# A change to a kernel

A Trainium2 kernel in raw Bass. Each change is traced through the code before it is run; then its result is given, and at the end why.

## The inputs

From the reference program:

~~~python
kernel_name = 'mk_gnn_ffn_d1_gnn_r32_2bf8f6'
~~~

The reference program's inputs, by name, type and shape:

~~~text
x: float32 [50000, 768]
src: int32 [25000]
dst: int32 [25000]
L0_gnn_W: float32 [64, 64]
L0_gnn_attn_l: float32 [1, 12, 64]
L0_gnn_attn_r: float32 [1, 12, 64]
L0_gnn_W_res: float32 [64, 64]
L0_ffn_moe0_W1: float32 [768, 96]
L0_ffn_moe0_b1: float32 [96]
L0_ffn_moe0_W2: float32 [96, 768]
L0_ffn_moe0_b2: float32 [768]
L0_ffn_A1_W: float32 [5, 768, 96]
L0_ffn_A1_b: float32 [5, 96]
L0_ffn_A2_W: float32 [5, 96, 768]
L0_ffn_A2_b: float32 [5, 768]
L0_ffn_G_W: float32 [6, 768, 2]
L0_ffn_mids: int32 [64]
~~~

## The kernel

This version passes the check below. Parts that the changes do not touch are left out, as marked.

~~~python
import numpy as np
import concourse.bass as bass
from concourse import mybir
from contextlib import ExitStack
N_NODES = 50000
N_EDGES = 25000
D = 768
HEADS = 12
DH = D // HEADS
HID = 96
NCLS = 6
NEXP = 5
P = 128
NC = D // P
HC = P // DH
PAIR = 2
U = 28
XR = 14
GR = 7
NT = -(-N_NODES // (P * U)) * U
NQ = NT // PAIR
NP = NT * P
G = 7
BODY = 2 * G
EC = -(-N_EDGES // (P * BODY)) * BODY
NG = EC // G
NB = EC // BODY
EP = EC * P
HG = G * HEADS
EH = EC // 2
FTW = P + HC
PAD_NODE = NP - 1
NO_ROW = 1 << 20
BIG = 1e30
EPS = 1e-5
N_MEMSETS = 10
SLOPE = 0.2
L_NORM = 8
L_FT = 9
L_E = 10
L_SUM = 20
L_AGG = 21
L_BASE = 3
L_RES = 4
L_Y = 5
L_SQ = 6
L_N2 = 9
L_T2 = 10
L_UP = 11
L_DOWN = 14
L_OUT = 15
L_XT = 3
L_ST = 20
GT0 = [[0, 1, 0, 0, 1, 0], [0, 1, 0, 0, 0, 1], [0, 0, 1, 0, 1, 0],
       [0, 0, 1, 0, 0, 1], [0, 0, 0, 1, 1, 0], [0, 0, 0, 1, 0, 1]]
PAIRS = [[(j - 1, k - 1) for j in range(1, 6) for k in range(1, 6) if j != k and g[j] and g[k]] for g in GT0]
def turns(eng, n, drain):
    yield 0
    yield 1
    with eng.Fori(2, n) as b:
        yield b
    for b in range(drain):
        yield n + b
def settle(eng):
    eng.nop(nofuse=True)
def exists(t, n):
    return not isinstance(t, int) or 0 <= t < n
def at_least(eng, sem, value):
    if not isinstance(value, int) or value > 0:
        eng.wait_ge(sem, value)
def gnn_ffn_kernel(nc, x, x_cols, edges, dst_next, dst_prev, dst_ends, chunk_base, sel_heads,
# ... lines 72 to 74 left out
    i32 = mybir.dt.int32
    ALU = mybir.AluOpType
    ACT = mybir.ActivationFunctionType
    AX = mybir.AxisListType
    ds = bass.ds
    with ExitStack() as ctx:
        def sb(name, shape, dt=f32):
            return ctx.enter_context(nc.sbuf_tensor(name, shape, dt))
        def sem(name):
            return ctx.enter_context(nc.semaphore(name))
        agg_d = nc.dram_tensor("agg_scratch", [EP, D], f32).ap()
        tab_d = nc.dram_tensor("tab_scratch", [HG, NG, 4], f32).ap()
        row_d = nc.dram_tensor("row_scratch", [NP, 1], i32).ap()
        cls_d = nc.dram_tensor("cls_scratch", [NCLS, D], f32).ap()
        arena = sb("arena", [P, 42920])
        def part(lo, *shape, rows=P):
            size = 1
            for s in shape:
                size *= s
            flat = arena[0:rows, lo:lo + size]
            if len(shape) == 2:
                return flat.rearrange("p (a b) -> p a b", b=shape[1])
            if len(shape) == 3:
                return flat.rearrange("p (a b c) -> p a b c", b=shape[1], c=shape[2])
            return flat
# ... lines 100 to 117 left out
        row_i = part(16128, 2, EC).bitcast(i32)
        row_f = part(16520, 2, EC)
        eq_f = part(16912, EC)
        sel_sb = part(17108, D, rows=HEADS)
        tb = part(17876, EC, 4, rows=HEADS)
        link = part(18660, EC, rows=HEADS)
        g_f = part(18856, EC, rows=HEADS)
        coef_b = part(19052, 2, 4, EC)
        fix_t = part(20620, 2, EC)
        chain_d = part(21012, 2, EC)
        chain_o = part(21504, 2, EC + 1)
        chain_m = part(21900, 2, EC)
        o_last = part(22292, 2, D, rows=EH)
        o_first = part(23828, 2, D, rows=EH)
        fix_rows = part(25364, 2, D, rows=EH)
        pens = part(34216, 2, EC, rows=HEADS)
        m_run = part(34608, EC + 1, rows=HEADS)
        t_run = part(34806, EC + 1, rows=HEADS)
        gap = part(35004, 4, EC, rows=HEADS)
        coef = part(35788, 4, EC, rows=HEADS)
# ... lines 138 to 144 left out
        ident = sb("ident", [P, P])
# ... lines 146 to 150 left out
        ones = sb("ones", [P, P])
# ... lines 152 to 161 left out
        e_all = sb("e_all", [P, EC + G, 4], i32)
        e_slot = sb("e_slot", [P, 2, G, 4], i32)
        dstbf = sb("dstbf", [P, EC])
# ... lines 165 to 182 left out
        tab = sb("tab", [HG, NG, 4])
        cb_sb = sb("cb_sb", [EH, 2])
        idx_f = sb("idx_f", [EH, 2])
        idx_i = sb("idx_i", [EH, 2], i32)
# ... lines 187 to 201 left out
        ps = ctx.enter_context(nc.psum_tensor("ps", [P, 8, 512], f32))
        def pair(n):
            return ps[:, 2 * n:2 * n + 2, :].rearrange("p a b -> p (a b)")[:, 0:D]
# ... lines 205 to 215 left out
        d_rowinit = sem("d_rowinit")
        s_eqf = sem("s_eqf")
        s_cnt = sem("s_cnt")
        s_idx = sem("s_idx")
# ... lines 220 to 222 left out
        d_scat = [sem(f"d_scat{u}") for u in range(2)]
        s_bn = sem("s_bn")
        s_ag = sem("s_ag")
# ... lines 226 to 234 left out
        s_txd = sem("s_txd")
# ... lines 236 to 239 left out
        s_ecol = sem("s_ecol")
# ... lines 241 to 251 left out
        s_tab = sem("s_tab")
# ... lines 253 to 258 left out
        s_eo = sem("s_eo")
        d_agg = [sem(f"d_agg{u}") for u in range(G)]
        d_tab = sem("d_tab")
        l_tab = sem("l_tab")
        d_last = sem("d_last")
        d_first = sem("d_first")
        s_gap = sem("s_gap")
        s_gexp = sem("s_gexp")
        s_coef = sem("s_coef")
        s_ftr = sem("s_ftr")
        s_cfe = sem("s_cfe")
        s_fixt = sem("s_fixt")
        s_ftb = sem("s_ftb")
        s_frow = sem("s_frow")
        d_fix = sem("d_fix")
        l_fix = sem("l_fix")
# ... lines 275 to 317 left out
        NCONST = 10
        VW = 2 * HEADS + 2
        OFF = 2 * HEADS
        block = ctx.enter_context(nc.Block())
        @block.sync
        def _(sp):
            sp.dma_start(ident[:], eye).then_inc(l_const, 16)
            sp.dma_start(w_dup[:, 0:DH], w_gnn).then_inc(l_const, 16)
            sp.dma_start(w_dup[:, DH:P], w_gnn).then_inc(l_const, 16)
            sp.dma_start(attn_sb[:], attn).then_inc(l_const, 16)
            sp.dma_start(wgv[:, :, 0:P], w_gnn_bd[:, None, :].to_broadcast([P, NC, P])).then_inc(l_const, 16)
            sp.dma_start(wr_bd[:], w_res_bd).then_inc(l_const, 16)
            sp.dma_start(w1_sb[:], w1.rearrange("(c p) h -> p c h", p=P)).then_inc(l_const, 16)
# ... lines 331 to 334 left out
            sp.dma_start(a1b_sb[:], a1b).then_inc(l_cls, 16)
            sp.dma_start(cb_sb[:], chunk_base).then_inc(l_fix, 16)
            sp.wait_ge(s_rowinit, 1)
            sp.dma_start(row_d.rearrange("(p n) o -> p (n o)", p=P), row_init).then_inc(d_rowinit, 16)
            for b in turns(sp, NB, 2):
                for i in range(BODY):
                    co_ = BODY * b + i - L_AGG
                    if exists(co_, EC):
                        v = (i - L_AGG) % G
                        sp.wait_ge(s_eo, co_ + 1)
                        sp.dma_start(agg_v[ds(co_, 1)].rearrange("a p d -> p (a d)"), agg_ring[:, v, :])\
                            .then_inc(d_agg[v], 16)
            sp.wait_ge(s_ecol, EC)
            sp.wait_ge(s_txd, EC)
            sp.wait_ge(s_ag, 2 * EC)
            sp.dma_start(row_i, dst_ends.rearrange("(o n) e -> o n e", o=1).to_broadcast([P, 2, EC])).then_inc(l_fix, 16)
            sp.dma_start(sel_sb, sel_heads).then_inc(l_fix, 16)
            sp.wait_ge(s_tab, NG)
            sp.dma_start(tab_d, tab[:]).then_inc(d_tab, 16)
            sp.wait_ge(d_tab, 16)
            for k in range(G):
                sp.dma_start(tb.rearrange("h (g k) n -> h g k n", k=G)[:, :, k, :],
                             tab_d[k * HEADS:(k + 1) * HEADS]).then_inc(l_tab, 16)
            for u in range(G):
                sp.wait_ge(d_agg[u], 16 * (EC // G))
            sp.dma_start(o_last, tail_v[:, :, P - 1, :]).then_inc(d_last, 16)
            for u in range(2):
                sp.wait_ge(d_scat[u], 16 * (EC // 2))
# ... lines 363 to 412 left out
        def _(pool):
            pool.wait_ge(d_rowinit, 16)
            for b in turns(pool, NB, 1):
                for i in range(BODY):
                    c = BODY * b + i
                    k = i % G
                    if exists(c, EC):
# ... lines 420 to 425 left out
                        pool.indirect_dma_start(xs_ring[:, i, :], None, x,
                                                bass.IndirectOffsetOnAxis(e_slot[:, e, k, 0:1], 0)).then_inc(d_ge[i], 16)
                        pool.indirect_dma_start(xd_ring[:, i, :], None, x,
                                                bass.IndirectOffsetOnAxis(e_slot[:, e, k, 1:2], 0)).then_inc(d_ge[i], 16)
                        pool.indirect_dma_start(row_d, bass.IndirectOffsetOnAxis(e_slot[:, e, k, 2:3], 0),
                                                e_slot[:, e, k, 3:4], None, bounds_check=NP - 1, oob_is_err=False)\
                            .then_inc(d_scat[e], 16)
# ... lines 433 to 438 left out
            for u in range(G):
                pool.wait_ge(d_agg[u], 16 * (EC // G))
            pool.wait_ge(s_idx, 1)
            for n in range(2):
                pool.indirect_dma_start(o_first[:, n, :], None, agg_d,
                                        bass.IndirectOffsetOnAxis(idx_i[:, n:n + 1], 0)).then_inc(d_first, 16)
            pool.wait_ge(s_frow, NC)
            pool.wait_ge(d_last, 16)
            pool.wait_ge(d_first, 32)
            for n in range(2):
                pool.indirect_dma_start(agg_d, bass.IndirectOffsetOnAxis(idx_i[:, n:n + 1], 0),
                                        fix_rows[:, n, :], None).then_inc(d_fix, 16)
            pool.wait_ge(d_fix, 32)
            for b in turns(pool, NT // U, 1):
                for u in range(U):
# ... lines 454 to 467 left out
                    if exists(ty, NT):
# ... lines 469 to 474 left out
                        pool.tensor_scalar(n2[:, v % 2, :], y_ring[:, v, :], nm_n[:, w, k:k + 1],
                                           r_n[:, w, PAIR + k:PAIR + k + 1], ALU.add, ALU.mult).then_inc(s_n2, 1)
                    if exists(tb_, NT):
                        v = (u - L_BASE) % XR
                        g = (u - L_BASE) % GR
                        pool.wait_ge(d_x[v // PAIR], 32 * (2 * b + (u - L_BASE) // XR + 1))
                        pool.wait_ge(s_base, tb_ + 1)
                        settle(pool)
                        pool.indirect_dma_start(g_ring[:, g, :], None, agg_d,
                                                bass.IndirectOffsetOnAxis(nrow[:, v:v + 1], 0),
                                                bounds_check=EP - 1, oob_is_err=False).then_inc(d_g[g], 16)
                    q = b * (U // PAIR) + u // PAIR
                    if u % PAIR == 0 and exists(q - 1, NQ + 3):
# ... lines 488 to 492 left out
        def _(act):
            act.dma_start(e_all[:], edges).then_inc(l_edges, 16)
            act.dma_start(dstp, dst_prev).then_inc(l_edges, 16)
            act.dma_start(dstn, dst_next).then_inc(l_edges, 16)
# ... lines 497 to 527 left out
            act.wait_ge(s_gap, 1)
            nc.scalar.activation(gap, gap, ACT.Exp).then_inc(s_gexp, 1)
            for j in range(NC):
                w = j % 2
                act.wait_ge(s_ftr, j + 1)
                at_least(act, s_fixt, j - 1)
                nc.scalar.activation(coef_b[:, w, :, :].rearrange("p (a b) e -> p a b e", a=2),
                                     ps[:, 2 * w:2 * w + 2, 0:2 * EC].rearrange("p a (b e) -> p a b e", e=EC),
                                     ACT.Copy).then_inc(s_cfe, 1)
                act.wait_ge(s_ftb, j + 1)
                nc.scalar.activation(fix_rows[:, :, j * P:(j + 1) * P],
                                     ps[0:EH, 6 + w, 0:2 * P].rearrange("p (n f) -> p n f", n=2), ACT.Copy)\
                    .then_inc(s_frow, 1)
            for b in turns(act, NT // U, 1):
                for u in range(U):
                    t = b * U + u
                    th = b * (U // PAIR) + (u - L_UP - 2) // PAIR
                    if (u - L_UP) % PAIR == 0 and exists(th, NQ):
# ... lines 546 to 550 left out
                        at_least(act, s_down, PAIR * th - PAIR)
                        nc.scalar.activation(h_hi[0:HID, v, :], ps[0:HID, 6 + v, 0:PAIR * P], ACT.Copy).then_inc(s_hhi, 1)
                    ts = t - 1
                    if u % PAIR == 0 and exists(ts, NT):
# ... lines 555 to 596 left out
        def _(pe):
            pe.wait_ge(l_const, 16 * NCONST)
            pe.wait_ge(s_memset, N_MEMSETS)
            nc.tensor.matmul(ps[:, 0, 0:2 * HEADS], w_dup, attn_sb[:], start=True, stop=True).then_inc(s_attn, 1)
            pe.wait_ge(s_v, 4)
            for c in range(NC):
                last = nc.tensor.matmul(ps[:, 1, 0:2 * HEADS], ones[:], v_sb[:, OFF * c:OFF * c + OFF],
                                        start=(c == 0), stop=(c == NC - 1))
            last.then_inc(s_sv, 1)
            nc.tensor.matmul(ps[:, 2, 0:P], ones[:], wr_bd[:], start=True, stop=True).then_inc(s_csr, 1)
            pe.wait_ge(s_v, 5)
            pe.wait_ge(s_wgv, 3)
            def transposes(dst, src, done):
                for c in range(NC):
                    last = nc.tensor.transpose(dst[:, c * P:(c + 1) * P], src[:, c * P:(c + 1) * P], ident[:])
                last.then_inc(done, 1)
# ... lines 613 to 665 left out
            pe.wait_ge(s_eqf, 1)
            for n in range(2):
                last = nc.tensor.matmul(ps[0:EH, 6, n:n + 1], eq_f[:, n * EH:(n + 1) * EH], ones[:, 0:1],
                                        start=True, stop=True)
            last.then_inc(s_cnt, 1)
            pe.wait_ge(s_coef, 1)
            pe.wait_ge(l_fix, 48)
            pe.wait_ge(d_last, 16)
            pe.wait_ge(d_first, 32)
            pe.wait_ge(s_eo, EC)
            pe.wait_ge(s_idx, 1)
            for j in range(NC):
                w = j % 2
                f = slice(j * P, (j + 1) * P)
                at_least(pe, s_fixt, j - 1)
                for a in range(4):
                    nc.tensor.matmul(ps[:, 2 * w + a // 2, a % 2 * EC:(a % 2 + 1) * EC], sel_sb[:, f], coef[:, a, :],
                                     start=True, stop=True)
                for n in range(2):
                    nc.tensor.transpose(ps[:, 4 + w, n * EH:(n + 1) * EH], o_last[:, n, f], ident[0:EH, 0:EH])
                for n in range(2):
                    last = nc.tensor.transpose(ps[:, 4 + w, EC + n * EH:EC + (n + 1) * EH], o_first[:, n, f],
                                               ident[0:EH, 0:EH])
                last.then_inc(s_ftr, 1)
                jb = j - 1
                if jb >= 0:
                    pe.wait_ge(s_fixt, jb + 1)
                    at_least(pe, s_frow, jb - 1)
                    for n in range(2):
                        last = nc.tensor.transpose(ps[0:EH, 6 + jb % 2, n * P:(n + 1) * P],
                                                   fix_t[:, jb % 2, n * EH:(n + 1) * EH], ident[:])
                    last.then_inc(s_ftb, 1)
            pe.wait_ge(s_fixt, NC)
            pe.wait_ge(s_frow, NC - 2)
            for n in range(2):
                last = nc.tensor.transpose(ps[0:EH, 6 + (NC - 1) % 2, n * P:(n + 1) * P],
                                           fix_t[:, (NC - 1) % 2, n * EH:(n + 1) * EH], ident[:])
            last.then_inc(s_ftb, 1)
            pe.wait_ge(s_frow, NC)
# ... lines 705 to 765 left out
        def _(dve):
            done = [0]
            def link_up(ins):
                done[0] += 1
                ins.then_inc(s_dve, 1)
                dve.wait_ge(s_dve, done[0])
            V = nc.vector
# ... lines 773 to 812 left out
            link_up(V.tensor_copy(w2_hi[:], w2_sb))
            V.tensor_tensor(w2_lo[:], w2_sb, w2_hi[:].bitcast(f32), ALU.subtract).then_inc(s_wgv, 1)
            dve.wait_ge(s_csr, 1)
            V.tensor_copy(csr[:], ps[:, 2, 0:P])
            V.tensor_scalar(csr_neg[:], ps[:, 2, 0:P], -1.0, None, ALU.mult).then_inc(s_wgv, 1)
            def per_head(a):
                return a.rearrange("p (n h) -> p n h", h=HC)
            for b in turns(dve, NB, 2):
                for i in range(BODY):
# ... lines 822 to 824 left out
                    if (i + 6) % G == 0 and exists(ge, NG):
                        q = (i + 6) // G
                        at_least(dve, d_scat[q % 2], 16 * G * (b + q // 2))
                        V.tensor_copy(e_slot[:, q % 2, :, :].rearrange("p a b -> p (a b)"),
                                      e_all[:, ds(G * ge, G), :].rearrange("p a b -> p (a b)")).then_inc(s_es, 1)
                    gv = 2 * b + (i - 7) // G
                    if k == 0 and exists(gv, NG):
                        w = (i - 7) // G % 2
                        dve.wait_ge(s_ag, 2 * G * (gv + 1))
                        V.tensor_scalar(ve_a[:, w, :].rearrange("p (g n) -> p g n", n=2), mvs[:, w, :, 1:4:2],
                                        EPS, None, ALU.add).then_inc(s_ve, 1)
                    gn = 2 * b + (i - 8) // G
                    if k == 1 and exists(gn, NG):
# ... lines 838 to 846 left out
                        V.tensor_copy(same_x[:, w, :].rearrange("p (g h) -> p g h", h=HEADS),
                                      same_f[:, ds(G * gn, G)][:, :, None].to_broadcast([P, G, HEADS])).then_inc(s_dsl, 1)
                    cm = c - L_SUM
                    if exists(cm, EC):
# ... lines 851 to 855 left out
                        V.tensor_tensor(msg, msg,
                                        per_head(alpha[:, w, j * HEADS:(j + 1) * HEADS])[:, :, :, None]
                                        .to_broadcast([P, NC, HC, DH]), ALU.mult).then_inc(s_msg, 1)
                    ca = c - L_AGG
                    if exists(ca, EC):
# ... lines 861 to 865 left out
                        V.scalar_tensor_tensor(agg_ring[:, j, :].rearrange("p (c f) -> p c f", f=P),
                                               csr[:, None, :].to_broadcast([P, NC, P]), nmd_b[:, w, j:j + 1],
                                               pair(2).rearrange("p (c f) -> p c f", f=P), ALU.mult, ALU.add)\
                            .then_inc(s_eo, 1)
                    ce = c - L_E
                    if exists(ce, EC):
# ... lines 872 to 928 left out
                    if exists(c, EC):
# ... lines 930 to 938 left out
                        for side in range(2):
                            settle(dve)
                            V.bn_aggr(mvs[:, w, j, 2 * side:2 * side + 2],
                                      bn_a[:, i % 2, side, :, :].rearrange("p a b -> p (a b)")).then_inc(s_ag, 1)
            dve.wait_ge(l_fix, 48)
            link_up(V.tensor_copy(row_f, row_i))
            V.tensor_tensor(eq_f, dstbf[:], row_f[:, 0, :], ALU.is_equal).then_inc(s_eqf, 1)
            link_up(V.memset(link, 0.0))
            link_up(V.tensor_tensor(link[:, 1:EC], row_f[0:HEADS, 0, 1:EC], row_f[0:HEADS, 1, 0:EC - 1], ALU.is_equal))
            link_up(V.tensor_tensor(g_f, row_f[0:HEADS, 0, :], row_f[0:HEADS, 1, :], ALU.is_equal))
            link_up(V.tensor_tensor(g_f, g_f, link, ALU.mult))
            link_up(V.tensor_scalar(pens[:, 0, :], g_f, 1.0, BIG, ALU.subtract, ALU.mult))
            link_up(V.tensor_scalar(pens[:, 1, :], link, 1.0, BIG, ALU.subtract, ALU.mult))
            link_up(V.memset(m_run, 0.0))
            link_up(V.memset(t_run, 1.0))
            dve.wait_ge(s_cnt, 1)
            link_up(V.tensor_tensor(idx_f[:], ps[0:EH, 6, 0:2], cb_sb[:], ALU.add))
            V.tensor_copy(idx_i[:], idx_f[:]).then_inc(s_idx, 1)
            dve.wait_ge(l_tab, 16 * G)
            m_f, m_l, s_f, s_l = (tb[:, :, n] for n in range(4))
            m_old, m_new = m_run[:, 0:EC], m_run[:, 1:EC + 1]
            t_old, t_new = t_run[:, 0:EC], t_run[:, 1:EC + 1]
            link_up(V.tensor_tensor_scan(m_new, pens[:, 0, :], m_l, -BIG, ALU.add, ALU.max))
            link_up(V.tensor_tensor(gap[:, 0, :], m_old, m_new, ALU.subtract))
            link_up(V.tensor_tensor(gap[:, 1, :], m_l, m_new, ALU.subtract))
            link_up(V.tensor_tensor(gap[:, 2, :], m_old, pens[:, 1, :], ALU.add))
            link_up(V.tensor_tensor(coef[:, 0, :], gap[:, 2, :], m_f, ALU.max))
            link_up(V.tensor_tensor(gap[:, 2, :], m_old, coef[:, 0, :], ALU.subtract))
            link_up(V.tensor_tensor(gap[:, 3, :], m_f, coef[:, 0, :], ALU.subtract))
            V.tensor_scalar(gap, gap, 0.0, -100.0, ALU.min, ALU.max).then_inc(s_gap, 1)
            dve.wait_ge(s_gexp, 1)
            link_up(V.tensor_tensor(gap[:, 0, :], gap[:, 0, :], g_f, ALU.mult))
            link_up(V.tensor_tensor(gap[:, 1, :], gap[:, 1, :], s_l, ALU.mult))
            link_up(V.tensor_tensor(gap[:, 2, :], gap[:, 2, :], link, ALU.mult))
            link_up(V.tensor_tensor(gap[:, 3, :], gap[:, 3, :], s_f, ALU.mult))
            link_up(V.tensor_tensor_scan(t_new, gap[:, 0, :], gap[:, 1, :], 0.0, ALU.mult, ALU.add))
            link_up(V.tensor_tensor(gap[:, 0:4:2, :], gap[:, 0:4:2, :], t_old[:, None, :].to_broadcast([HEADS, 2, EC]),
                                    ALU.mult))
            link_up(V.reciprocal(coef[:, 0, :], t_new))
            link_up(V.tensor_tensor(coef[:, 2, :], gap[:, 2, :], gap[:, 3, :], ALU.add))
            link_up(V.reciprocal(coef[:, 2, :], coef[:, 2, :]))
            link_up(V.tensor_tensor(coef[:, 1, :], gap[:, 1, :], coef[:, 0, :], ALU.mult))
            link_up(V.tensor_tensor(coef[:, 0, :], gap[:, 0, :], coef[:, 0, :], ALU.mult))
            link_up(V.tensor_tensor(coef[:, 3, :], gap[:, 3, :], coef[:, 2, :], ALU.mult))
            link_up(V.tensor_tensor(coef[:, 2, :], gap[:, 2, :], coef[:, 2, :], ALU.mult))
            link_up(V.memset(chain_o, 0.0))
            V.memset(fix_t, 0.0).then_inc(s_coef, 1)
            for j in range(NC):
                w = j % 2
                dve.wait_ge(s_ftr, j + 1)
                dve.wait_ge(s_cfe, j + 1)
                link_up(V.tensor_tensor(chain_d[:, w, :], ps[:, 4 + w, 0:EC], coef_b[:, w, 1, :], ALU.mult))
                link_up(V.tensor_tensor_scan(chain_o[:, w, 1:EC + 1], coef_b[:, w, 0, :], chain_d[:, w, :], 0.0,
                                             ALU.mult, ALU.add))
                link_up(V.tensor_tensor(chain_m[:, w, :], ps[:, 4 + w, EC:2 * EC], coef_b[:, w, 3, :], ALU.mult))
                link_up(V.tensor_tensor(chain_d[:, w, :], chain_o[:, w, 0:EC], coef_b[:, w, 2, :], ALU.mult))
                at_least(dve, s_ftb, j - 1)
                V.tensor_tensor(fix_t[:, w, :], chain_m[:, w, :], chain_d[:, w, :], ALU.add).then_inc(s_fixt, 1)
            for u in range(G):
                dve.wait_ge(d_agg[u], 16 * (EC // G))
            dve.wait_ge(d_fix, 32)
            for b in turns(dve, NT // U, 1):
                for u in range(U):
                    t = b * U + u
                    to = t - L_OUT
                    if exists(to, NT):
                        v = (u - L_OUT) % XR
                        dve.wait_ge(s_down, to + 1)
                        if isinstance(b, int) and to < PAIR:
                            V.tensor_copy(cls_x[:, to, :], y_ring[0:NCLS // PAIR, v, :]).then_inc(s_clsx, 1)
                            dve.wait_ge(s_clsx, to + 1)
                        V.tensor_tensor(y_ring[:, v, :], y_ring[:, v, :], pair(2), ALU.add).then_inc(s_o, 1)
                    ty = t - L_Y
                    if exists(ty, NT):
# ... lines 1013 to 1091 left out
def kernel(x, src, dst, L0_gnn_W, L0_gnn_attn_l, L0_gnn_attn_r, L0_gnn_W_res, L0_ffn_moe0_W1, L0_ffn_moe0_b1,
# ... lines 1093 to 1096 left out
    def rows(a, n, fill):
        a = np.asarray(a)
        return np.concatenate([a, np.full((n - a.shape[0],) + a.shape[1:], fill, a.dtype)])
    def block_diagonal(w):
        out = np.zeros((P, P), w.dtype)
        for i in range(HC):
            out[i * DH:(i + 1) * DH, i * DH:(i + 1) * DH] = w.T
        return out
# ... lines 1105 to 1137 left out
    for name, a in arrays.items():
        a = np.ascontiguousarray(a)
        sent[f"in_{name}"] = a
        args.append(nc.dram_tensor(f"in_{name}", a.shape, mybir.dt.from_np(a.dtype), kind="ExternalInput").ap())
    args.append(nc.dram_tensor("out", (NP, D), mybir.dt.float32, kind="ExternalOutput").ap())
# ... lines 1143 to 1146 left out
~~~

## The check

Each version is built for the chip and then run in the instruction-level simulator with its race detector on. The run must end, and the outputs must be finite and agree with the reference within bounds. A version can fail by a data race, a semaphore race, a deadlock, NaN or inf, wrong values, a read of memory that it has not written, or a refusal by the build. The simulator fills memory that was never written with NaN and refuses most reads of bytes that still belong to an earlier tile. The race detector takes semaphore waits and drains, with what follows from them, as order. Queue order serves between TensorE's matmuls and transposes, except in the row-tile case below; on another engine it does not order a compute instruction's write after an earlier compute instruction's read, whatever the distance. It also counts as data races, when nothing orders them, two engines on one PSUM bank and 32-partition quadrant, reads included; two matmuls from different row tiles of one tiling mode into one bank and quadrant; and two Pool instructions in which different Q7 cores both read or both write the same 16 partitions, the cores being counted from each operand's start partition. A wait on an engine's compute instruction covers its earlier compute instructions. Most reads of SBUF or PSUM bytes last written under another tensor's name are refused, padding included.

## Change 1, to the kernel above

~~~diff
--- before.py
+++ after.py
@@ -86,7 +86,7 @@
         tab_d = nc.dram_tensor("tab_scratch", [HG, NG, 4], f32).ap()
         row_d = nc.dram_tensor("row_scratch", [NP, 1], i32).ap()
         cls_d = nc.dram_tensor("cls_scratch", [NCLS, D], f32).ap()
-        arena = sb("arena", [P, 42920])
+        arena = sb("arena", [P, 44480])
         def part(lo, *shape, rows=P):
             size = 1
             for s in shape:
@@ -115,26 +115,24 @@
         a1_sb = part(0, NC, NEXP, HID)
         a2_sb = part(2880, NEXP, D, rows=HID + 1)
         co = part(6720, 3, D, rows=NCLS)
-        row_i = part(16128, 2, EC).bitcast(i32)
-        row_f = part(16520, 2, EC)
-        eq_f = part(16912, EC)
-        sel_sb = part(17108, D, rows=HEADS)
         tb = part(17876, EC, 4, rows=HEADS)
-        link = part(18660, EC, rows=HEADS)
-        g_f = part(18856, EC, rows=HEADS)
-        coef_b = part(19052, 2, 4, EC)
-        fix_t = part(20620, 2, EC)
-        chain_d = part(21012, 2, EC)
-        chain_o = part(21504, 2, EC + 1)
-        chain_m = part(21900, 2, EC)
+        gap = part(19052, 4, EC, rows=HEADS)
+        coef = part(19836, 4, EC, rows=HEADS)
+        m_run = part(20620, EC + 1, rows=HEADS)
+        t_run = part(20817, EC + 1, rows=HEADS)
+        coef_t = part(21020, 2, 3, HEADS, rows=EH)
         o_last = part(22292, 2, D, rows=EH)
         o_first = part(23828, 2, D, rows=EH)
         fix_rows = part(25364, 2, D, rows=EH)
-        pens = part(34216, 2, EC, rows=HEADS)
-        m_run = part(34608, EC + 1, rows=HEADS)
-        t_run = part(34806, EC + 1, rows=HEADS)
-        gap = part(35004, 4, EC, rows=HEADS)
-        coef = part(35788, 4, EC, rows=HEADS)
+        chain_o = part(27000, NC, EC + 1)
+        keep_b = part(28200, NC, EC)
+        sel_sb = part(42920, D, rows=HEADS)
+        link = part(43688, EC, rows=HEADS)
+        g_f = part(43884, EC, rows=HEADS)
+        pens = part(44080, 2, EC, rows=HEADS)
+        row_i = part(23600, 2, EC).bitcast(i32)
+        row_f = part(24000, 2, EC)
+        eq_f = part(24400, EC)
         w2_sb = part(21504, D, rows=HID + 1)
         w_dup = part(22272, P, rows=DH)
         dstp = part(22400, EC).bitcast(i32)
@@ -221,6 +219,7 @@
         s_es = sem("s_es")
         d_ge = [sem(f"d_ge{u}") for u in range(BODY)]
         d_scat = [sem(f"d_scat{u}") for u in range(2)]
+        d_scat_first = sem("d_scat_first")
         s_bn = sem("s_bn")
         s_ag = sem("s_ag")
         s_ve = sem("s_ve")
@@ -265,8 +264,13 @@
         s_gap = sem("s_gap")
         s_gexp = sem("s_gexp")
         s_coef = sem("s_coef")
+        s_ctp = sem("s_ctp")
+        s_cte = sem("s_cte")
+        s_olast = sem("s_olast")
+        s_keep = sem("s_keep")
+        s_keb = sem("s_keb")
+        s_ofirst = sem("s_ofirst")
         s_ftr = sem("s_ftr")
-        s_cfe = sem("s_cfe")
         s_fixt = sem("s_fixt")
         s_ftb = sem("s_ftb")
         s_frow = sem("s_frow")
@@ -334,6 +338,8 @@
             sp.dma_start(gw_sb[:], gw.rearrange("(c p) g -> p c g", p=P)).then_inc(l_cls, 16)
             sp.dma_start(a1b_sb[:], a1b).then_inc(l_cls, 16)
             sp.dma_start(cb_sb[:], chunk_base).then_inc(l_fix, 16)
+            sp.dma_start(row_i, dst_ends.rearrange("(o n) e -> o n e", o=1).to_broadcast([P, 2, EC])).then_inc(l_fix, 16)
+            sp.dma_start(sel_sb, sel_heads).then_inc(l_fix, 16)
             sp.wait_ge(s_rowinit, 1)
             sp.dma_start(row_d.rearrange("(p n) o -> p (n o)", p=P), row_init).then_inc(d_rowinit, 16)
             for b in turns(sp, NB, 2):
@@ -344,22 +350,12 @@
                         sp.wait_ge(s_eo, co_ + 1)
                         sp.dma_start(agg_v[ds(co_, 1)].rearrange("a p d -> p (a d)"), agg_ring[:, v, :])\
                             .then_inc(d_agg[v], 16)
-            sp.wait_ge(s_ecol, EC)
-            sp.wait_ge(s_txd, EC)
-            sp.wait_ge(s_ag, 2 * EC)
-            sp.dma_start(row_i, dst_ends.rearrange("(o n) e -> o n e", o=1).to_broadcast([P, 2, EC])).then_inc(l_fix, 16)
-            sp.dma_start(sel_sb, sel_heads).then_inc(l_fix, 16)
-            sp.wait_ge(s_tab, NG)
-            sp.dma_start(tab_d, tab[:]).then_inc(d_tab, 16)
-            sp.wait_ge(d_tab, 16)
-            for k in range(G):
-                sp.dma_start(tb.rearrange("h (g k) n -> h g k n", k=G)[:, :, k, :],
-                             tab_d[k * HEADS:(k + 1) * HEADS]).then_inc(l_tab, 16)
             for u in range(G):
                 sp.wait_ge(d_agg[u], 16 * (EC // G))
             sp.dma_start(o_last, tail_v[:, :, P - 1, :]).then_inc(d_last, 16)
-            for u in range(2):
-                sp.wait_ge(d_scat[u], 16 * (EC // 2))
+            sp.wait_ge(d_scat_first, 16 * G)
+            sp.wait_ge(d_scat[0], 16 * (EC // 2 - G))
+            sp.wait_ge(d_scat[1], 16 * (EC // 2))
             for b in turns(sp, NT // U, 1):
                 for u in range(U):
                     t = b * U + u
@@ -411,7 +407,6 @@
             sp.wait_ge(d_cls, 16)
         @block.gpsimd
         def _(pool):
-            pool.wait_ge(d_rowinit, 16)
             for b in turns(pool, NB, 1):
                 for i in range(BODY):
                     c = BODY * b + i
@@ -427,9 +422,16 @@
                                                 bass.IndirectOffsetOnAxis(e_slot[:, e, k, 0:1], 0)).then_inc(d_ge[i], 16)
                         pool.indirect_dma_start(xd_ring[:, i, :], None, x,
                                                 bass.IndirectOffsetOnAxis(e_slot[:, e, k, 1:2], 0)).then_inc(d_ge[i], 16)
-                        pool.indirect_dma_start(row_d, bass.IndirectOffsetOnAxis(e_slot[:, e, k, 2:3], 0),
-                                                e_slot[:, e, k, 3:4], None, bounds_check=NP - 1, oob_is_err=False)\
-                            .then_inc(d_scat[e], 16)
+                        if isinstance(b, int) and c == G:
+                            pool.wait_ge(d_rowinit, 16)
+                        if isinstance(b, int) and BODY <= c < BODY + G:
+                            pool.indirect_dma_start(row_d, bass.IndirectOffsetOnAxis(e_all[:, i, 2:3], 0),
+                                                    e_all[:, i, 3:4], None, bounds_check=NP - 1, oob_is_err=False)\
+                                .then_inc(d_scat_first, 16)
+                        if not isinstance(b, int) or c >= G:
+                            pool.indirect_dma_start(row_d, bass.IndirectOffsetOnAxis(e_slot[:, e, k, 2:3], 0),
+                                                    e_slot[:, e, k, 3:4], None, bounds_check=NP - 1, oob_is_err=False)\
+                                .then_inc(d_scat[e], 16)
                     gp = 2 * b + (i - 10) // G
                     if k == 10 % G and exists(gp, NG):
                         w = (i - 10) // G % 2
@@ -442,13 +444,16 @@
             for n in range(2):
                 pool.indirect_dma_start(o_first[:, n, :], None, agg_d,
                                         bass.IndirectOffsetOnAxis(idx_i[:, n:n + 1], 0)).then_inc(d_first, 16)
-            pool.wait_ge(s_frow, NC)
-            pool.wait_ge(d_last, 16)
             pool.wait_ge(d_first, 32)
+            pool.wait_ge(s_cte, 1)
+            pool.tensor_tensor(o_first.rearrange("p n (h d) -> p n h d", h=HEADS),
+                               o_first.rearrange("p n (h d) -> p n h d", h=HEADS),
+                               coef_t[:, :, 2, :][:, :, :, None].to_broadcast([EH, 2, HEADS, DH]), ALU.mult)\
+                .then_inc(s_ofirst, 1)
             for n in range(2):
+                pool.wait_ge(s_frow, n + 1)
                 pool.indirect_dma_start(agg_d, bass.IndirectOffsetOnAxis(idx_i[:, n:n + 1], 0),
                                         fix_rows[:, n, :], None).then_inc(d_fix, 16)
-            pool.wait_ge(d_fix, 32)
             for b in turns(pool, NT // U, 1):
                 for u in range(U):
                     t = b * U + u
@@ -479,6 +484,8 @@
                         g = (u - L_BASE) % GR
                         pool.wait_ge(d_x[v // PAIR], 32 * (2 * b + (u - L_BASE) // XR + 1))
                         pool.wait_ge(s_base, tb_ + 1)
+                        if isinstance(b, int) and tb_ == 0:
+                            pool.wait_ge(d_fix, 32)
                         settle(pool)
                         pool.indirect_dma_start(g_ring[:, g, :], None, agg_d,
                                                 bass.IndirectOffsetOnAxis(nrow[:, v:v + 1], 0),
@@ -525,19 +532,19 @@
                         at_least(act, s_sum, cf - BODY + 1)
                         nc.scalar.activation(ft_ring[:, vf, :, :].rearrange("p (a b) w -> p a b w", a=2), ft_ps, ACT.Copy)\
                             .then_inc(s_eft, 1)
+            act.wait_ge(s_tab, NG)
+            act.dma_start(tab_d, tab[:]).then_inc(d_tab, 16)
+            act.wait_ge(s_txd, EC)
+            act.wait_ge(s_ag, 2 * EC)
+            act.wait_ge(d_tab, 16)
+            for k in range(G):
+                act.dma_start(tb.rearrange("h (g k) n -> h g k n", k=G)[:, :, k, :],
+                              tab_d[k * HEADS:(k + 1) * HEADS]).then_inc(l_tab, 16)
             act.wait_ge(s_gap, 1)
             nc.scalar.activation(gap, gap, ACT.Exp).then_inc(s_gexp, 1)
-            for j in range(NC):
-                w = j % 2
-                act.wait_ge(s_ftr, j + 1)
-                at_least(act, s_fixt, j - 1)
-                nc.scalar.activation(coef_b[:, w, :, :].rearrange("p (a b) e -> p a b e", a=2),
-                                     ps[:, 2 * w:2 * w + 2, 0:2 * EC].rearrange("p a (b e) -> p a b e", e=EC),
-                                     ACT.Copy).then_inc(s_cfe, 1)
-                act.wait_ge(s_ftb, j + 1)
-                nc.scalar.activation(fix_rows[:, :, j * P:(j + 1) * P],
-                                     ps[0:EH, 6 + w, 0:2 * P].rearrange("p (n f) -> p n f", n=2), ACT.Copy)\
-                    .then_inc(s_frow, 1)
+            act.wait_ge(s_keep, 1)
+            nc.scalar.activation(keep_b.rearrange("p (a b) e -> p a b e", b=2),
+                                 ps[:, 3:6, 0:2 * EC].rearrange("p a (b e) -> p a b e", e=EC), ACT.Copy).then_inc(s_keb, 1)
             for b in turns(act, NT // U, 1):
                 for u in range(U):
                     t = b * U + u
@@ -606,6 +613,11 @@
             nc.tensor.matmul(ps[:, 2, 0:P], ones[:], wr_bd[:], start=True, stop=True).then_inc(s_csr, 1)
             pe.wait_ge(s_v, 5)
             pe.wait_ge(s_wgv, 3)
+            pe.wait_ge(s_eqf, 1)
+            for n in range(2):
+                last = nc.tensor.matmul(ps[0:EH, 6, n:n + 1], eq_f[:, n * EH:(n + 1) * EH], ones[:, 0:1],
+                                        start=True, stop=True)
+            last.then_inc(s_cnt, 1)
             def transposes(dst, src, done):
                 for c in range(NC):
                     last = nc.tensor.transpose(dst[:, c * P:(c + 1) * P], src[:, c * P:(c + 1) * P], ident[:])
@@ -663,45 +675,29 @@
                             last = nc.tensor.matmul(ps[:, 6, 0:HEADS], xd_t[:, vf % 2, n * P:(n + 1) * P],
                                                     v2c[:, n, :], start=(n == 0), stop=(n == NC - 1))
                         last.then_inc(s_sc, 1)
-            pe.wait_ge(s_eqf, 1)
+            pe.wait_ge(s_coef, 1)
+            for a in range(3):
+                for n in range(2):
+                    last = nc.tensor.transpose(ps[0:EH, 7, (3 * n + a) * HEADS:(3 * n + a + 1) * HEADS],
+                                               coef[:, a + 1, n * EH:(n + 1) * EH], ident[0:HEADS, 0:HEADS])
+            last.then_inc(s_ctp, 1)
+            pe.wait_ge(l_fix, 48)
+            for j in range(NC):
+                last = nc.tensor.matmul(ps[:, 3 + j // 2, j % 2 * EC:(j % 2 + 1) * EC], sel_sb[:, j * P:(j + 1) * P],
+                                        coef[:, 0, :], start=True, stop=True)
+            last.then_inc(s_keep, 1)
+            pe.wait_ge(s_olast, 1)
+            for j in range(NC):
+                for n in range(2):
+                    last = nc.tensor.transpose(ps[:, j // 2, j % 2 * EC + n * EH:j % 2 * EC + (n + 1) * EH],
+                                               o_last[:, n, j * P:(j + 1) * P], ident[0:EH, 0:EH])
+                last.then_inc(s_ftr, 1)
             for n in range(2):
-                last = nc.tensor.matmul(ps[0:EH, 6, n:n + 1], eq_f[:, n * EH:(n + 1) * EH], ones[:, 0:1],
-                                        start=True, stop=True)
-            last.then_inc(s_cnt, 1)
-            pe.wait_ge(s_coef, 1)
-            pe.wait_ge(l_fix, 48)
-            pe.wait_ge(d_last, 16)
-            pe.wait_ge(d_first, 32)
-            pe.wait_ge(s_eo, EC)
-            pe.wait_ge(s_idx, 1)
-            for j in range(NC):
-                w = j % 2
-                f = slice(j * P, (j + 1) * P)
-                at_least(pe, s_fixt, j - 1)
-                for a in range(4):
-                    nc.tensor.matmul(ps[:, 2 * w + a // 2, a % 2 * EC:(a % 2 + 1) * EC], sel_sb[:, f], coef[:, a, :],
-                                     start=True, stop=True)
-                for n in range(2):
-                    nc.tensor.transpose(ps[:, 4 + w, n * EH:(n + 1) * EH], o_last[:, n, f], ident[0:EH, 0:EH])
-                for n in range(2):
-                    last = nc.tensor.transpose(ps[:, 4 + w, EC + n * EH:EC + (n + 1) * EH], o_first[:, n, f],
-                                               ident[0:EH, 0:EH])
-                last.then_inc(s_ftr, 1)
-                jb = j - 1
-                if jb >= 0:
-                    pe.wait_ge(s_fixt, jb + 1)
-                    at_least(pe, s_frow, jb - 1)
-                    for n in range(2):
-                        last = nc.tensor.transpose(ps[0:EH, 6 + jb % 2, n * P:(n + 1) * P],
-                                                   fix_t[:, jb % 2, n * EH:(n + 1) * EH], ident[:])
-                    last.then_inc(s_ftb, 1)
-            pe.wait_ge(s_fixt, NC)
-            pe.wait_ge(s_frow, NC - 2)
-            for n in range(2):
-                last = nc.tensor.transpose(ps[0:EH, 6 + (NC - 1) % 2, n * P:(n + 1) * P],
-                                           fix_t[:, (NC - 1) % 2, n * EH:(n + 1) * EH], ident[:])
-            last.then_inc(s_ftb, 1)
-            pe.wait_ge(s_frow, NC)
+                for j in range(NC):
+                    pe.wait_ge(s_fixt, NC if n else j + 1)
+                    last = nc.tensor.transpose(ps[0:EH, 6 + j // 4 if n == 0 else j // 4, j % 4 * P:(j % 4 + 1) * P],
+                                               chain_o[:, j, n * EH:(n + 1) * EH], ident[:])
+                last.then_inc(s_ftb, 1)
             for b in turns(pe, NT // U, 1):
                 for u in range(U):
                     t = b * U + u
@@ -824,7 +820,7 @@
                     ge = 2 * b + (i + 6) // G
                     if (i + 6) % G == 0 and exists(ge, NG):
                         q = (i + 6) // G
-                        at_least(dve, d_scat[q % 2], 16 * G * (b + q // 2))
+                        at_least(dve, d_scat[q % 2], 16 * G * b)
                         V.tensor_copy(e_slot[:, q % 2, :, :].rearrange("p a b -> p (a b)"),
                                       e_all[:, ds(G * ge, G), :].rearrange("p a b -> p (a b)")).then_inc(s_es, 1)
                     gv = 2 * b + (i - 7) // G
@@ -833,6 +829,20 @@
                         dve.wait_ge(s_ag, 2 * G * (gv + 1))
                         V.tensor_scalar(ve_a[:, w, :].rearrange("p (g n) -> p g n", n=2), mvs[:, w, :, 1:4:2],
                                         EPS, None, ALU.add).then_inc(s_ve, 1)
+                    if isinstance(b, int) and c == 8:
+                        dve.wait_ge(l_fix, 48)
+                        link_up(V.tensor_copy(row_f, row_i))
+                        V.tensor_tensor(eq_f, dstbf[:], row_f[:, 0, :], ALU.is_equal).then_inc(s_eqf, 1)
+                        link_up(V.memset(link, 0.0))
+                        link_up(V.tensor_tensor(link[:, 1:EC], row_f[0:HEADS, 0, 1:EC], row_f[0:HEADS, 1, 0:EC - 1],
+                                                ALU.is_equal))
+                        link_up(V.tensor_tensor(g_f, row_f[0:HEADS, 0, :], row_f[0:HEADS, 1, :], ALU.is_equal))
+                        link_up(V.tensor_tensor(g_f, g_f, link, ALU.mult))
+                        link_up(V.tensor_scalar(pens[:, 0, :], g_f, 1.0, BIG, ALU.subtract, ALU.mult))
+                        link_up(V.tensor_scalar(pens[:, 1, :], link, 1.0, BIG, ALU.subtract, ALU.mult))
+                        dve.wait_ge(s_cnt, 1)
+                        link_up(V.tensor_tensor(idx_f[:], ps[0:EH, 6, 0:2], cb_sb[:], ALU.add))
+                        V.tensor_copy(idx_i[:], idx_f[:]).then_inc(s_idx, 1)
                     gn = 2 * b + (i - 8) // G
                     if k == 1 and exists(gn, NG):
                         w = (i - 8) // G % 2
@@ -856,6 +866,39 @@
                         V.tensor_tensor(msg, msg,
                                         per_head(alpha[:, w, j * HEADS:(j + 1) * HEADS])[:, :, :, None]
                                         .to_broadcast([P, NC, HC, DH]), ALU.mult).then_inc(s_msg, 1)
+                    if isinstance(b, int) and c == EC + 16:
+                        m_f, m_l, s_f, s_l = (tb[:, :, n] for n in range(4))
+                        m_old, m_new = m_run[:, 0:EC], m_run[:, 1:EC + 1]
+                        t_old, t_new = t_run[:, 0:EC], t_run[:, 1:EC + 1]
+                        link_up(V.memset(m_run, 0.0))
+                        link_up(V.memset(t_run, 1.0))
+                        dve.wait_ge(l_tab, 16 * G)
+                        link_up(V.tensor_tensor_scan(m_new, pens[:, 0, :], m_l, -BIG, ALU.add, ALU.max))
+                        link_up(V.tensor_tensor(gap[:, 0, :], m_old, m_new, ALU.subtract))
+                        link_up(V.tensor_tensor(gap[:, 1, :], m_l, m_new, ALU.subtract))
+                        link_up(V.tensor_tensor(gap[:, 2, :], m_old, pens[:, 1, :], ALU.add))
+                        link_up(V.tensor_tensor(coef[:, 0, :], gap[:, 2, :], m_f, ALU.max))
+                        link_up(V.tensor_tensor(gap[:, 2, :], m_old, coef[:, 0, :], ALU.subtract))
+                        link_up(V.tensor_tensor(gap[:, 3, :], m_f, coef[:, 0, :], ALU.subtract))
+                        V.tensor_scalar(gap, gap, 0.0, -100.0, ALU.min, ALU.max).then_inc(s_gap, 1)
+                    if isinstance(b, int) and c == EC + 18:
+                        dve.wait_ge(s_gexp, 1)
+                        link_up(V.tensor_tensor(gap[:, 0, :], gap[:, 0, :], g_f, ALU.mult))
+                        link_up(V.tensor_tensor(gap[:, 1, :], gap[:, 1, :], s_l, ALU.mult))
+                        link_up(V.tensor_tensor(gap[:, 2, :], gap[:, 2, :], link, ALU.mult))
+                        link_up(V.tensor_tensor(gap[:, 3, :], gap[:, 3, :], s_f, ALU.mult))
+                        link_up(V.tensor_tensor_scan(t_new, gap[:, 0, :], gap[:, 1, :], 0.0, ALU.mult, ALU.add))
+                        link_up(V.tensor_tensor(gap[:, 0:4:2, :], gap[:, 0:4:2, :],
+                                                t_old[:, None, :].to_broadcast([HEADS, 2, EC]), ALU.mult))
+                        link_up(V.reciprocal(coef[:, 0, :], t_new))
+                        link_up(V.tensor_tensor(coef[:, 1, :], gap[:, 1, :], coef[:, 0, :], ALU.mult))
+                    if isinstance(b, int) and c == EC + 19:
+                        link_up(V.tensor_tensor(coef[:, 2, :], gap[:, 2, :], gap[:, 3, :], ALU.add))
+                        link_up(V.reciprocal(coef[:, 2, :], coef[:, 2, :]))
+                        link_up(V.tensor_tensor(coef[:, 0, :], gap[:, 0, :], coef[:, 0, :], ALU.mult))
+                        link_up(V.tensor_tensor(coef[:, 3, :], gap[:, 3, :], coef[:, 2, :], ALU.mult))
+                        link_up(V.tensor_tensor(coef[:, 2, :], gap[:, 2, :], coef[:, 2, :], ALU.mult))
+                        V.memset(chain_o[:, :, 0:1], 0.0).then_inc(s_coef, 1)
                     ca = c - L_AGG
                     if exists(ca, EC):
                         v = (i - L_AGG) % BODY
@@ -940,63 +983,31 @@
                             settle(dve)
                             V.bn_aggr(mvs[:, w, j, 2 * side:2 * side + 2],
                                       bn_a[:, i % 2, side, :, :].rearrange("p a b -> p (a b)")).then_inc(s_ag, 1)
-            dve.wait_ge(l_fix, 48)
-            link_up(V.tensor_copy(row_f, row_i))
-            V.tensor_tensor(eq_f, dstbf[:], row_f[:, 0, :], ALU.is_equal).then_inc(s_eqf, 1)
-            link_up(V.memset(link, 0.0))
-            link_up(V.tensor_tensor(link[:, 1:EC], row_f[0:HEADS, 0, 1:EC], row_f[0:HEADS, 1, 0:EC - 1], ALU.is_equal))
-            link_up(V.tensor_tensor(g_f, row_f[0:HEADS, 0, :], row_f[0:HEADS, 1, :], ALU.is_equal))
-            link_up(V.tensor_tensor(g_f, g_f, link, ALU.mult))
-            link_up(V.tensor_scalar(pens[:, 0, :], g_f, 1.0, BIG, ALU.subtract, ALU.mult))
-            link_up(V.tensor_scalar(pens[:, 1, :], link, 1.0, BIG, ALU.subtract, ALU.mult))
-            link_up(V.memset(m_run, 0.0))
-            link_up(V.memset(t_run, 1.0))
-            dve.wait_ge(s_cnt, 1)
-            link_up(V.tensor_tensor(idx_f[:], ps[0:EH, 6, 0:2], cb_sb[:], ALU.add))
-            V.tensor_copy(idx_i[:], idx_f[:]).then_inc(s_idx, 1)
-            dve.wait_ge(l_tab, 16 * G)
-            m_f, m_l, s_f, s_l = (tb[:, :, n] for n in range(4))
-            m_old, m_new = m_run[:, 0:EC], m_run[:, 1:EC + 1]
-            t_old, t_new = t_run[:, 0:EC], t_run[:, 1:EC + 1]
-            link_up(V.tensor_tensor_scan(m_new, pens[:, 0, :], m_l, -BIG, ALU.add, ALU.max))
-            link_up(V.tensor_tensor(gap[:, 0, :], m_old, m_new, ALU.subtract))
-            link_up(V.tensor_tensor(gap[:, 1, :], m_l, m_new, ALU.subtract))
-            link_up(V.tensor_tensor(gap[:, 2, :], m_old, pens[:, 1, :], ALU.add))
-            link_up(V.tensor_tensor(coef[:, 0, :], gap[:, 2, :], m_f, ALU.max))
-            link_up(V.tensor_tensor(gap[:, 2, :], m_old, coef[:, 0, :], ALU.subtract))
-            link_up(V.tensor_tensor(gap[:, 3, :], m_f, coef[:, 0, :], ALU.subtract))
-            V.tensor_scalar(gap, gap, 0.0, -100.0, ALU.min, ALU.max).then_inc(s_gap, 1)
-            dve.wait_ge(s_gexp, 1)
-            link_up(V.tensor_tensor(gap[:, 0, :], gap[:, 0, :], g_f, ALU.mult))
-            link_up(V.tensor_tensor(gap[:, 1, :], gap[:, 1, :], s_l, ALU.mult))
-            link_up(V.tensor_tensor(gap[:, 2, :], gap[:, 2, :], link, ALU.mult))
-            link_up(V.tensor_tensor(gap[:, 3, :], gap[:, 3, :], s_f, ALU.mult))
-            link_up(V.tensor_tensor_scan(t_new, gap[:, 0, :], gap[:, 1, :], 0.0, ALU.mult, ALU.add))
-            link_up(V.tensor_tensor(gap[:, 0:4:2, :], gap[:, 0:4:2, :], t_old[:, None, :].to_broadcast([HEADS, 2, EC]),
-                                    ALU.mult))
-            link_up(V.reciprocal(coef[:, 0, :], t_new))
-            link_up(V.tensor_tensor(coef[:, 2, :], gap[:, 2, :], gap[:, 3, :], ALU.add))
-            link_up(V.reciprocal(coef[:, 2, :], coef[:, 2, :]))
-            link_up(V.tensor_tensor(coef[:, 1, :], gap[:, 1, :], coef[:, 0, :], ALU.mult))
-            link_up(V.tensor_tensor(coef[:, 0, :], gap[:, 0, :], coef[:, 0, :], ALU.mult))
-            link_up(V.tensor_tensor(coef[:, 3, :], gap[:, 3, :], coef[:, 2, :], ALU.mult))
-            link_up(V.tensor_tensor(coef[:, 2, :], gap[:, 2, :], coef[:, 2, :], ALU.mult))
-            link_up(V.memset(chain_o, 0.0))
-            V.memset(fix_t, 0.0).then_inc(s_coef, 1)
+            coef_v = coef_t.rearrange("p n a h -> p (n a h)")
+            dve.wait_ge(s_ctp, 1)
+            V.tensor_copy(coef_v, ps[0:EH, 7, 0:6 * HEADS]).then_inc(s_cte, 1)
+            dve.wait_ge(s_cte, 1)
+            dve.wait_ge(d_last, 16)
+            V.tensor_tensor(o_last.rearrange("p n (h d) -> p n h d", h=HEADS),
+                            o_last.rearrange("p n (h d) -> p n h d", h=HEADS),
+                            coef_t[:, :, 0, :][:, :, :, None].to_broadcast([EH, 2, HEADS, DH]), ALU.mult)\
+                .then_inc(s_olast, 1)
             for j in range(NC):
-                w = j % 2
-                dve.wait_ge(s_ftr, j + 1)
-                dve.wait_ge(s_cfe, j + 1)
-                link_up(V.tensor_tensor(chain_d[:, w, :], ps[:, 4 + w, 0:EC], coef_b[:, w, 1, :], ALU.mult))
-                link_up(V.tensor_tensor_scan(chain_o[:, w, 1:EC + 1], coef_b[:, w, 0, :], chain_d[:, w, :], 0.0,
-                                             ALU.mult, ALU.add))
-                link_up(V.tensor_tensor(chain_m[:, w, :], ps[:, 4 + w, EC:2 * EC], coef_b[:, w, 3, :], ALU.mult))
-                link_up(V.tensor_tensor(chain_d[:, w, :], chain_o[:, w, 0:EC], coef_b[:, w, 2, :], ALU.mult))
-                at_least(dve, s_ftb, j - 1)
-                V.tensor_tensor(fix_t[:, w, :], chain_m[:, w, :], chain_d[:, w, :], ALU.add).then_inc(s_fixt, 1)
+                dve.wait_ge(s_ftr, 2 * (j // 2) + 2)
+                dve.wait_ge(s_keb, 1)
+                V.tensor_tensor_scan(chain_o[:, j, 1:EC + 1], keep_b[:, j, :],
+                                     ps[:, j // 2, j % 2 * EC:(j % 2 + 1) * EC], 0.0,
+                                     ALU.mult, ALU.add).then_inc(s_fixt, 1)
+            for n in range(2):
+                back = (pair(3) if n == 0 else pair(0))[0:EH, :]
+                dve.wait_ge(s_ftb, n + 1)
+                link_up(V.tensor_tensor(fix_rows[:, n, :].rearrange("p (h d) -> p h d", h=HEADS),
+                                        back.rearrange("p (h d) -> p h d", h=HEADS),
+                                        coef_t[:, n, 1, :][:, :, None].to_broadcast([EH, HEADS, DH]), ALU.mult))
+                dve.wait_ge(s_ofirst, 1)
+                V.tensor_tensor(fix_rows[:, n, :], fix_rows[:, n, :], o_first[:, n, :], ALU.add).then_inc(s_frow, 1)
             for u in range(G):
                 dve.wait_ge(d_agg[u], 16 * (EC // G))
-            dve.wait_ge(d_fix, 32)
             for b in turns(dve, NT // U, 1):
                 for u in range(U):
                     t = b * U + u
~~~

### Trace

1. Hunks in order.
   - The arena grows from 42920 to 44480 columns. Correction parts move: gap, coef, m_run, t_run, coef_t to 19052..21092; row_i/row_f/eq_f to 23600..24596; chain_o 27000, keep_b 28200; sel_sb/link/g_f/pens 42920..44472.
   - Semaphores: d_scat_first, s_ctp, s_cte, s_olast, s_keep, s_keb, s_ofirst are added; s_cfe goes.
   - SP loads row_i and sel_sb at the start. The tab round trip moves to ACT.
   - Pool: group 0's scatter is postponed to c=14..20; an o_first multiply is added; the d_fix wait moves.
   - ACT: one keep_b copy (banks 3-5) replaces the per-j copies.
   - PE: the count matmul (bank 6) comes before the loop; coef transposes go to bank 7, keep matmuls to 3-5, o_last transposes to 0-2, back transposes to 6,7 and 0,1.
   - DVE: the fix arithmetic moves to c==8, EC+16, EC+18, EC+19; the tail is rewritten.

2. Sizes. EC=196, NG=28, NB=14, EH=98, NC=6. pens ends at 44080+392=44472, inside 44480. chain_o ends at 27000+1182=28182, below 28200. coef_t ends at 21020+72=21092. The growth is 6240 bytes per partition; other tensors are left out, so no total can be formed.

3. Does the postponed scatter break the counts? Slot 0 carries groups 0,2,..,26, of which group 0 no longer increments `d_scat[0]`: 13 groups, 91 DMAs, and SP waits `16 * (EC // 2 - G)` = 16*91. Slot 1 has 98. DVE at body b, i=8 rewrites slot 0 with group 2b+2; groups 2..2b have been scattered, which is b groups, and the wait is 112*b. At i=1, slot 1 holds b earlier groups, again 112*b. Both are exact totals of what can be in flight.

4. With group 0's scatter gone, does anything protect e_slot slot 0 at c=8, where the wait is 0? The gathers of c=0..6 read columns 0 and 1. The statistics block for chunk c runs on DVE in turn c and consumes both gathered rows; its wait lines are left out, but it needs both gathers landed. The late scatter reads `e_all[:, i, 2:3]`, with no printed writer after its load. `d_rowinit` is waited at c=7, before the first scatter.

5. c==8 block. PE now stops on `pe.wait_ge(s_eqf, 1)` before its loop. Can DVE reach c=8 without PE? Its printed work there is e_slot copies, the statistics and ve_a; score work starts at c=10 (L_E). Then DVE posts s_eqf, PE posts s_cnt and DVE continues: no cycle in printed lines. idx_f reads bank 6, and PE's later scores write bank 6. The aggregate adds `csr` times `nmd_b` to an unscaled `pair(2)`, so rows appear to be scaled before transposing, with values produced in the gn block that follows. The deciding lines are left out.

6. c==EC+16 = 212 is body 15, i=2. turns(dve, NB, 2) yields 14 and 15 as ints, c up to 223, so 212, 214 and 215 are all traced. DVE waits `l_tab` 112 = 7 loads, issued by ACT after its loop. ACT's printed need on the late loop is s_sum >= cf-13, at most 182, met well before 212. The s_tab producer is left out. The m_run memset falls on old row-ring bytes; DVE has already consumed all scores by turn 205.

7. Arithmetic of the coefficients. coef[1] = gap1/t_new, coef[0] = gap0/t_new, coef[2], coef[3] scaled by the reciprocal of gap2+gap3: the same as before. Transposes take coef[1..3] for n=0,1 into columns (3n+a)*12, 72 in all, matching coef_t [n, a, h]. Multiplying o_last by coef[1] before the transpose equals the former chain_d. fix = coef[2]*chain_o(shifted) + coef[3]*o_first also matches.

8. Now PSUM at the loop's end. DVE order in turn 215 (EC+19): cm = 195 multiply, then the block ending `V.memset(chain_o[:, :, 0:1], 0.0).then_inc(s_coef, 1)`, then ca = 215-21 = 194. In turn 216, ca = 195: scalar_tensor_tensor reads `pair(2)` and increments s_eo to 196. pair(2) is `ps[:, 4:6, :]`, banks 4 and 5.

9. PE after its loop: `pe.wait_ge(s_coef, 1)`, six transposes into bank 7, `pe.wait_ge(l_fix, 48)`, then `nc.tensor.matmul(ps[:, 3 + j // 2, ...], sel_sb..., coef[:, 0, :])`. j=2,3 write bank 4, j=4,5 write bank 5, columns 0..391, all four quadrants. Is that write ordered after DVE's pair(2) read for chunk 195? s_coef comes from turn 215, one turn too early; it covers DVE only up to cm=195 and ca=193. l_fix was complete since the start. The removed block had `pe.wait_ge(s_eo, EC)`, which supplied exactly this edge, and no added line does.

10. Could an in-loop PE wait cover it? PE writes chunk 195's sum into pair(2) before DVE can read it, so a reuse wait before that write can only ask for s_eo = 195, chunk 194's read. The final value 196 follows PE's own last sum; no later sum exists to wait for it. `pe.wait_ge(s_olast, 1)`, which would imply turn 216, stands after the keep matmuls. Lines 613-665 are partly left out, but only an otherwise purposeless wait for 196 would help.

11. Consequence. PE may overwrite the sum of chunk 195 before or while DVE reads it. The Trainium skill's PSUM page says two engines on one bank and quadrant at once raise a collision and that nothing arbitrates; the detector counts it too. PE needs only s_coef, the last sum, and six small transposes, so overlap is quite likely in time as well.

12. Remaining places. keep_b is copied by ACT after s_keep, from banks 3-5, shape [P,3,2,196] into 6*196. The scan waits s_ftr 2,2,4,4,6,6, so a bank is read only once both of its chunks are in. Back transposes for n=1 wait for s_fixt 6 before writing banks 0,1. For n=0, banks 6 and 7 hold 4 and 2 blocks, pair(3); bank 7's coef columns were read before s_olast. Pool's multiply waits d_first and s_cte; the scatter waits s_frow n+1 and the first g gather waits d_fix 32.

13. Weighing. Scatter counts, arithmetic and later bank use close. The missing order between DVE's chunk-195 read of banks 4,5 and PE's keep matmuls does not, on any schedule of the printed waits. Wrong values could accompany it, but the detector should name the race first. Forecast: data race.

Verdict before the run: it fails with a data race (chance of passing: 7 in 100).

### Result

The version failed with a data race.

~~~text
PsumBankConflict: PSUM bank conflict (core 0): DVE READ(ps) and the earlier PE WRITE(ps) both use PSUM bank 4, partitions 0-31, and nothing orders them: the earlier instruction is PE instruction #5424 and engine DVE is only synchronized with PE instructions through #5414.
Prior Instruction I-6880 :  PE Matmult out=[dt.float32@ps_set+2244:[[4096, 128], [1, 196]]] in=[dt.float32@arena_set+19836:[[44480, 12], [1, 196]], dt.float32@arena_set+43304:[[44480, 12], [1, 128]]] start_tensor_calc=True stop_tensor_calc=True tile_size=(32, 128) tile_position=(0, 0) 
Current Instruction I-11318 : DVE TensorScalarPtr wait:S[d_agg6]>=432 out=[dt.float32@arena_set+42152:[[44480, 128], [1, 768]]] in=[dt.float32@csr_set:[[128, 128], [0, 6], [1, 128]], dt.float32@nmd_b_set+13:[[14, 128], [1, 1]], dt.float32@ps_set+2048:[[4096, 128], [1, 768]]] op0=AluOpType.mult reverse0=False op1=AluOpType.add reverse1=False apply_transpose=False is_tensor_scalar_addr=False is_scalar_tensor_tensor=True is_tensor_tensor_scan=False negate_second_output=False  update:S[s_eo]++1
~~~

## Trying a fix

Step 9 found it: PE's keep matmul writes ps columns from 2244 in bank 4, against DVE's `pair(2)` read updating `s_eo`. `pe.wait_ge(s_eo, EC)` must return before them. The deleted `pe.wait_ge(s_frow, NC)` is a like gap before PE's last loop; `s_frow` now reaches 2.

~~~diff
--- before.py
+++ after.py
@@ -683,4 +683,5 @@
             last.then_inc(s_ctp, 1)
             pe.wait_ge(l_fix, 48)
+            pe.wait_ge(s_eo, EC)
             for j in range(NC):
                 last = nc.tensor.matmul(ps[:, 3 + j // 2, j % 2 * EC:(j % 2 + 1) * EC], sel_sb[:, j * P:(j + 1) * P],
@@ -699,4 +700,5 @@
                                                chain_o[:, j, n * EH:(n + 1) * EH], ident[:])
                 last.then_inc(s_ftb, 1)
+            pe.wait_ge(s_frow, 2)
             for b in turns(pe, NT // U, 1):
                 for u in range(U):
~~~

DVE brings `s_eo` to 196 in turn 216 before it waits for `s_ctp`, and `s_frow` to 2 without PE's last loop, so neither wait closes a cycle. The second orders PE's later bank writes after DVE's reads of `pair(3)` and `pair(0)`. The risk left is a fault the first one hid: arena reuse by left-out rings, or the `d_fix` wait taken from DVE. Space does not change. Chance of passing: 69 in 100.

The patched version passed the check.

The run confirms the restored `pe.wait_ge(s_eo, EC)`; the patched version was not run on a chip. That wait cures the fault. The second hunk, `pe.wait_ge(s_frow, 2)`, was not tested alone: calling the place "a like gap" guessed at left-out lines of PE's last loop. The pass does not show whether it is needed, and the PE lines that would are left out. It stands after the keep matmuls, so it cannot be what orders them.

## Why change 1 failed

The deciding rule is that two engines may not use one PSUM bank and quadrant unordered; it comes from the check and the Trainium skill's PSUM page. Before the change, the `s_eo` wait protected these lines. A chip could be harmed too (not run): the page reports a collision error and wrong reads, and even without overlap in time the matmul could overwrite the sum before DVE reads it.

The trace in hindsight. The forecast was right, by the real cause. Steps 8 and 9 decided it. In the old code the dropped `s_eo` wait was not the only such edge: `s_coef` was then posted after DVE's loop, and `d_last` came after every `d_agg`.

Step 10's claim about in-loop waits rested partly on left-out PE lines; the message settles it, since it has the PE write come before the DVE read, which a PE wait for `s_eo` of 196 would not allow. Step 11's timing of the overlap was a guess.

Steps 4, 5 and 6 also leaned on left-out lines: the statistics waits, the early DVE work at c=8, the `s_tab` producer and the old contents under `m_run`. The patched version's pass leaves none of these failing in the simulator, and the space total that step 2 could not form is settled by the build.

To carry over. When a tail block is rewritten and its signal is moved into a software-pipelined loop, list each wait the old block held and check that the new signal, or another wait before the overwriting instruction, still comes after the last lagged stage that reads the PSUM banks the tail overwrites.
